# A change to a kernel

A Trainium2 kernel in raw Bass. Each change is traced through the code before it is run; then its result is given, and at the end why.

## The reference

~~~python
import numpy as np
import jax
import jax.numpy as jnp
def _softmax(x, axis=-1):
    return jax.nn.softmax(x, axis=axis)
def _gelu(x):
    return jax.nn.gelu(x, approximate=True)
def _silu(x):
    return jax.nn.silu(x)
def _sigmoid(x):
    return jax.nn.sigmoid(x)
def _layernorm(x, axis=-1, eps=1e-05):
    m = jnp.mean(x, axis=axis, keepdims=True)
    v = jnp.var(x, axis=axis, keepdims=True)
    return (x - m) / jnp.sqrt(v + eps)
def _scatter_add(tgt, idx, src, axis=0):
    return tgt.at[idx].add(src)
def _segment_sum(src, seg, n):
    return jax.ops.segment_sum(src, seg, n)
kernel_name = 'mk_flamingo_gated_d1_seqx_r8_660eb1'
def setup_inputs(seed: int=0):
    np.random.seed(seed)
    _w = jnp.asarray
    def _rec_inputs():
        import jax
        import jax.numpy as jnp
        _rk = jax.random.key(seed)
        x = -0.000125 + 0.9999 * jax.random.normal(jax.random.fold_in(_rk, 1), (2, 256, 512), jnp.float32)
        _lenS = 256 - jax.random.randint(jax.random.fold_in(_rk, 7), (2,), 0, max(1, 256 // 4) + 1, jnp.int32)
        _lenS2 = 512 - jax.random.randint(jax.random.fold_in(_rk, 8), (2,), 0, max(1, 512 // 4) + 1, jnp.int32)
        _ctx_4096P = jax.random.normal(jax.random.fold_in(_rk, 11), (2, 16, 512), jnp.float32)
        _ctx_4096c = jax.random.dirichlet(jax.random.fold_in(_rk, 511), 0.3 * jnp.ones((16,), jnp.float32), (2, 512))
        _ctx_4096t = jnp.einsum('bsk,bkd->bsd', _ctx_4096c, _ctx_4096P)
        _ctx_4096t = _ctx_4096t * jax.lax.rsqrt(jnp.mean(jnp.square(_ctx_4096t)) + 1e-12) * 0.953939
        ctx_4096 = -5.72187e-05 + 0.999849 * (_ctx_4096t + 0.3 * jax.random.normal(jax.random.fold_in(_rk, 611), (2, 512, 512), jnp.float32))
        _g = jax.random.normal(jax.random.fold_in(_rk, 9001), (2, 1), jnp.float32)
        _g = jnp.sign(_g) * jnp.maximum(jnp.abs(_g), 1.0) + (_g == 0) * 1.0
        g_xattn = _g[0]
        g_ffn = _g[1]
        return (x, ctx_4096, g_xattn, g_ffn)
    x, ctx_4096, g_xattn, g_ffn = _rec_inputs()
    def _L0_xattn_setup():
        import jax, jax.numpy as jnp
        import numpy as np
        QMIN = 0.0
        QMAX = 255.0
        def fake_quant(x, scale, zp):
            s = scale.reshape(())
            z = zp.reshape(())
            q = jnp.clip(jnp.round(x / s + z), QMIN, QMAX)
            return (q - z) * s
        key = jax.random.key(seed)
        k1, k2 = jax.random.split(key)
        B, M, K, N = (4, 256, 512, 512)
        x1 = jax.random.normal(k1, (B, M, K), dtype=jnp.float32)
        x2 = jax.random.normal(k2, (B, K, N), dtype=jnp.float32)
        x1_scale = jnp.full((1,), 8.0 / 255.0, dtype=jnp.float32)
        x1_zp = jnp.full((1,), 128.0, dtype=jnp.float32)
        x2_scale = jnp.full((1,), 8.0 / 255.0, dtype=jnp.float32)
        x2_zp = jnp.full((1,), 128.0, dtype=jnp.float32)
        return {'x1': x1, 'x2': x2, 'x1_scale': x1_scale, 'x1_zp': x1_zp, 'x2_scale': x2_scale, 'x2_zp': x2_zp}
    _L0_xattn_all = _L0_xattn_setup()
    _L0_xattn_in = {k: v for k, v in _L0_xattn_all.items() if k in ('x1_scale', 'x1_zp', 'x2_scale', 'x2_zp')}
    del _L0_xattn_all
    def _L0_ffn_setup():
        import jax, jax.numpy as jnp
        import numpy as np
        FP8_MAX = 448.0
        CHUNK = 128
        def _quant_dequant_fp8(x):
            M, K = x.shape
            C = K // CHUNK
            xr = x.reshape(M, C, CHUNK)
            amax = jnp.max(jnp.abs(xr), axis=-1, keepdims=True)
            scale = jnp.maximum(amax, 0.0001) / FP8_MAX
            q = (xr / scale).astype(jnp.float8_e4m3fn)
            deq = q.astype(jnp.float32) * scale
            return deq.reshape(M, K)
        key = jax.random.key(seed)
        k0, k1, k2, k3, k4 = jax.random.split(key, 5)
        B, L, H, I = (2, 512, 512, 1792)
        X0 = jax.random.normal(k0, (B, L, H), dtype=jnp.float32)
        W0 = (jax.random.normal(k1, (I, H), dtype=jnp.float32) * 0.02).astype(jnp.bfloat16)
        bias0 = (jax.random.normal(k2, (I,), dtype=jnp.float32) * 0.02).astype(jnp.bfloat16)
        W1 = (jax.random.normal(k3, (H, I), dtype=jnp.float32) * 0.02).astype(jnp.bfloat16)
        bias1 = (jax.random.normal(k4, (H,), dtype=jnp.float32) * 0.02).astype(jnp.bfloat16)
        return {'X0': X0, 'W0': W0, 'bias0': bias0, 'W1': W1, 'bias1': bias1}
    _L0_ffn_all = _L0_ffn_setup()
    _L0_ffn_in = {k: v for k, v in _L0_ffn_all.items() if k in ('W0', 'bias0', 'W1', 'bias1')}
    del _L0_ffn_all
    return {'x': x, 'ctx_4096': ctx_4096, 'g_xattn': g_xattn, 'g_ffn': g_ffn, 'L0_xattn_x1_scale': _L0_xattn_in['x1_scale'], 'L0_xattn_x1_zp': _L0_xattn_in['x1_zp'], 'L0_xattn_x2_scale': _L0_xattn_in['x2_scale'], 'L0_xattn_x2_zp': _L0_xattn_in['x2_zp'], 'L0_ffn_W0': _L0_ffn_in['W0'], 'L0_ffn_bias0': _L0_ffn_in['bias0'], 'L0_ffn_W1': _L0_ffn_in['W1'], 'L0_ffn_bias1': _L0_ffn_in['bias1']}
def reference(x, ctx_4096, g_xattn, g_ffn, L0_xattn_x1_scale, L0_xattn_x1_zp, L0_xattn_x2_scale, L0_xattn_x2_zp, L0_ffn_W0, L0_ffn_bias0, L0_ffn_W1, L0_ffn_bias1):
    import jax
    import jax.numpy as jnp
    def _L0_xattn_ref(x1, x2, x1_scale, x1_zp, x2_scale, x2_zp):
        import jax, jax.numpy as jnp
        import numpy as np
        QMIN = 0.0
        QMAX = 255.0
        def fake_quant(x, scale, zp):
            s = scale.reshape(())
            z = zp.reshape(())
            q = jnp.clip(jnp.round(x / s + z), QMIN, QMAX)
            return (q - z) * s
        q1 = fake_quant(x1, x1_scale, x1_zp)
        q2 = fake_quant(x2, x2_scale, x2_zp)
        return jnp.matmul(q1, q2)
    def _L0_ffn_ref(X0, W0, bias0, W1, bias1):
        import jax, jax.numpy as jnp
        import numpy as np
        FP8_MAX = 448.0
        CHUNK = 128
        def _quant_dequant_fp8(x):
            M, K = x.shape
            C = K // CHUNK
            xr = x.reshape(M, C, CHUNK)
            amax = jnp.max(jnp.abs(xr), axis=-1, keepdims=True)
            scale = jnp.maximum(amax, 0.0001) / FP8_MAX
            q = (xr / scale).astype(jnp.float8_e4m3fn)
            deq = q.astype(jnp.float32) * scale
            return deq.reshape(M, K)
        B, L, H = X0.shape
        compute_dtype = W0.dtype
        X = X0.astype(compute_dtype).astype(jnp.float32).reshape(-1, H)
        W0d = _quant_dequant_fp8(W0.astype(jnp.float32))
        W1d = _quant_dequant_fp8(W1.astype(jnp.float32))
        Xd = _quant_dequant_fp8(X)
        D = Xd @ W0d.T + bias0.astype(jnp.float32)
        D = jax.nn.gelu(D, approximate=False)
        D = D.astype(compute_dtype).astype(jnp.float32)
        Dd = _quant_dequant_fp8(D)
        E = Dd @ W1d.T + bias1.astype(jnp.float32)
        return E.astype(compute_dtype).reshape(B, L, H)
    x = x + jnp.tanh(g_xattn[0]) * _L0_xattn_ref(_layernorm(x, axis=-1), ctx_4096, L0_xattn_x1_scale, L0_xattn_x1_zp, L0_xattn_x2_scale, L0_xattn_x2_zp)
    x = x + jnp.tanh(g_ffn[0]) * _L0_ffn_ref(_layernorm(x, axis=-1), L0_ffn_W0, L0_ffn_bias0, L0_ffn_W1, L0_ffn_bias1)
    return x
_drawn_inputs = setup_inputs
def setup_inputs(seed=0):
    import zlib
    import numpy as np
    out = dict(_drawn_inputs(seed))
    spreads = {}
    factors = {'L0_ffn_W0': 4.362, 'L0_ffn_bias0': 8.0, 'L0_ffn_W1': 4.159, 'L0_ffn_bias1': 48.32}
    for name, (base, spread) in spreads.items():
        noise = np.random.default_rng([zlib.crc32(name.encode()), seed]).standard_normal(out[name].shape)
        drawn = base * np.exp(spread * noise) if base else spread * noise
        out[name] = jnp.asarray(drawn.astype(out[name].dtype))
    for name, factor in factors.items():
        out[name] = (out[name] * factor).astype(out[name].dtype)
    return out
~~~

## The kernel

This version passes the check below.

~~~python
from contextlib import ExitStack
import concourse.bass as bass
from concourse import mybir
ALU = mybir.AluOpType
ACT = mybir.ActivationFunctionType
AX = mybir.AxisListType
F32 = mybir.dt.float32
F32R = mybir.dt.float32r
BF16 = mybir.dt.bfloat16
U16 = mybir.dt.uint16
U8 = mybir.dt.uint8
I32 = mybir.dt.int32
P = 128
FP8_MAX = 448.0
AMAX_FLOOR = 1e-4
LN_EPS = 1e-5
ROOT_MAGIC = 0x5F3759DF
ROOT_STEPS = 12
UNIT = 4
BUFS = 4
YBUFS = 3
DIAGS = 6
W1_BEFORE_X = 2
SHARES = [0, 0, 0, 0, 0, 3, 3, 3, 3, 3, 3, 3, 3, 3, 3, 3, 3, 3, 3, 3, 3, 3, 3, 3, 3]
def plan(HC, IC, TT):
    half = (IC + 1) // 2 // UNIT * UNIT + (UNIT if (IC + 1) // 2 % UNIT else 0)
    parts = [(0, half), (half, IC - half)]
    w0 = [("w0", k, 0, 2 * HC) for k in range(IC // 2)]
    xg = [("x", k, 0, 2 * HC) for k in range(TT // 2)]
    w1 = [("w1", h, c, n) for h in range(HC) for c, n in parts]
    dg = [("d", i, c, n) for i in range(TT) for c, n in parts]
    groups = w0 + w1[:W1_BEFORE_X] + xg + w1[W1_BEFORE_X:] + dg
    units = []
    for kind, k, c0, n in groups:
        if kind in ("w0", "x"):
            units.append([(kind, 2 * k + r, 0, HC) for r in range(2)])
        else:
            units.append([(kind, k, c, min(UNIT, c0 + n - c)) for c in range(c0, c0 + n, UNIT)])
    return groups, units
def gated_ffn(nc, x, ctx_in, g_xattn, g_ffn, s1, z1, s2, z2, W0, bias0, W1, bias1, out):
    B, S, H = x.shape
    K = ctx_in.shape[1]
    I = W0.shape[0]
    TOK = B * S
    TT = TOK // P
    TB = S // P
    HC = H // P
    IC = I // P
    KC = K // P
    assert K == H and KC == UNIT and HC == UNIT and IC % 2 == 0 and TT % 2 == 0
    groups, units = plan(HC, IC, TT)
    G = len(groups)
    first_unit = [sum(len(u) for u in units[:g]) for g in range(G + 1)]
    X0 = next(g for g in range(G) if groups[g][0] == "x")
    D0 = next(g for g in range(G) if groups[g][0] == "d")
    XEND = X0 + TT // 2
    QW = 2 * UNIT
    INV = 1.0 / (FP8_MAX * FP8_MAX)
    COLS = [(c, min(UNIT, IC - c)) for c in range(0, IC, UNIT)]
    JOBS = [(i, c, w) for i in range(TT) for c, w in COLS]
    slots = list(range(XEND, D0))
    jobs_at = {g: [n for n in range(len(JOBS)) if n * len(slots) // len(JOBS) == g - XEND] for g in slots}
    ATT_AT = {1 + i: i for i in range(TT)}
    X1_AT = {3 + i: i for i in range(TT)}
    ROOT_AT = {3 + 1: (0, 0), 3 + 2: (0, 8), 3 + 3: (2, 0), 3 + 4: (2, 8)}
    NORM_AT = {5 + i: i for i in range(TT)}
    MOVE_AT = {n: n for n in range(TT)}
    CTX_AT = {0 + n: n for n in range(2 * B)}
    assert 3 + TT - 2 <= X0 + TT // 2 - 3
    ACT_CHUNKS = [SHARES[g] for g in range(G)]
    with ExitStack() as ctx:
        def sb(name, shape, dt):
            return ctx.enter_context(nc.sbuf_tensor(name, shape, dt))
        def sem(name):
            return ctx.enter_context(nc.semaphore(name))
        xs = sb("xs", [P, TT, H], F32)
        cs = sb("cs", [P, B, KC, H], F32)
        w0s = sb("w0s", [P, IC, H], BF16)
        w1s = sb("w1s", [P, HC, I], BF16)
        b0s = sb("b0s", [1, I], BF16)
        b1s = sb("b1s", [1, H], BF16)
        prow = sb("prow", [1, 6], F32)
        ones = sb("ones", [1, P], F32)
        ident = sb("ident", [P, P], F32)
        scale_row = sb("scale_row", [1, P], BF16)
        pc = sb("pc", [P, 6], F32)
        S1, Z1, S2, Z2, GX, GF = [pc[:, n:n + 1] for n in range(6)]
        rs = sb("rs", [P, 2], F32)
        nz = sb("nz", [P, 2], F32)
        th = sb("th", [P, 2], F32)
        ss12 = sb("ss12", [P, 1], F32)
        att_gain = sb("att_gain", [P, 1], F32)
        stats = sb("stats", [P, TT, nc.vector.BN_STATS_DIM], F32)
        mv = sb("mv", [P, TT, nc.vector.BN_AGGR_DIM], F32)
        ve = sb("ve", [P, TT], F32)
        vh = sb("vh", [P, TT], F32)
        rr = sb("rr", [P, TT], F32)
        rstd = sb("rstd", [P, TT], F32)
        nmr = sb("nmr", [P, TT], F32)
        qx_scale = sb("qx_scale", [P, TT], F32)
        qx_mean = sb("qx_mean", [P, TT], F32)
        qx_bias = sb("qx_bias", [P, TT], F32)
        ln = sb("ln", [P, TT, H], F32)
        lq = sb("lq", [P, TT, H], U8)
        cq = sb("cq", [P, B, KC, H], U8)
        q1t = sb("q1t", [P, KC, TOK], F32)
        xb = sb("xb", [P, TT, H], BF16)
        am = sb("am", [P, BUFS, QW], F32)
        amf = sb("amf", [P, BUFS, QW], F32)
        qr = sb("qr", [P, BUFS, QW], F32)
        yy = sb("yy", [P, YBUFS, QW * P], F32)
        mag = sb("mag", [P, BUFS, QW * P], BF16)
        tt = sb("tt", [P, BUFS, QW * P], BF16)
        diag = sb("diag", [P, DIAGS, UNIT, P], BF16)
        w0t = sb("w0t", [P, HC, I], F32R)
        xt = sb("xt", [P, HC, TOK], F32R)
        w1t = sb("w1t", [P, IC, H], F32R)
        dt_ = sb("dt_", [P, 2, IC, P], F32R)
        dact = w0s[:, :, :].rearrange("p t h -> p (t h)")[:, 0:TT * I].rearrange("p (i n) -> p i n", i=TT)
        assert TT * I <= IC * H
        eb = sb("eb", [P, 2, H], BF16)
        tbank = ctx.enter_context(nc.psum_tensor("tbank", [P, 2, 512], F32))
        abank = ctx.enter_context(nc.psum_tensor("abank", [P, 2, 512], F32))
        fbank = ctx.enter_context(nc.psum_tensor("fbank", [P, 2, 512], F32))
        ebank = ctx.enter_context(nc.psum_tensor("ebank", [P, 2, 512], F32))
        FBANKS = [fbank[:, 0, :], fbank[:, 1, :], abank[:, 0, :], abank[:, 1, :]]
        x_in = [sem(f"x_in{b}") for b in range(B)]
        ctx_sem = [sem(f"ctx_sem{b}") for b in range(B)]
        w0_in = [sem(f"w0_in{n}") for n in range(IC // 2)]
        w1_in = [sem(f"w1_in{h}") for h in range(HC)]
        bias_in = sem("bias_in")
        par_in = sem("par_in")
        const_ready = sem("const_ready")
        ident_step = sem("ident_step")
        par_bc = sem("par_bc")
        par_ready = sem("par_ready")
        tanh_ready = sem("tanh_ready")
        dve_step = sem("dve_step")
        qx_ready = sem("qx_ready")
        norm_ready = sem("norm_ready")
        lq_step = sem("lq_step")
        fq_ready = sem("fq_ready")
        cq_step = sem("cq_step")
        cq_ready = sem("cq_ready")
        q1_tr = sem("q1_tr")
        q1_ready = sem("q1_ready")
        att_done = sem("att_done")
        x1_ready = sem("x1_ready")
        xb_ready = sem("xb_ready")
        amax_ready = sem("amax_ready")
        scale_ready = sem("scale_ready")
        y_dve = sem("y_dve")
        y_act = sem("y_act")
        exp_ready = sem("exp_ready")
        t_ready = sem("t_ready")
        diag_ready = sem("diag_ready")
        tr_done = sem("tr_done")
        op_ready = sem("op_ready")
        f1_done = sem("f1_done")
        d_ready = sem("d_ready")
        f2_done = sem("f2_done")
        e_ready = sem("e_ready")
        res_ready = sem("res_ready")
        out_sem = sem("out_sem")
        x_d = x.rearrange("b (t p) h -> p (b t) h", p=P)
        ctx_d = ctx_in.rearrange("b (c p) n -> p b c n", p=P)
        w0_d = W0.rearrange("(t p) h -> p t h", p=P)
        w1_d = W1.rearrange("(t p) i -> p t i", p=P)
        out_d = out.rearrange("b (t p) h -> p (b t) h", p=P)
        def source(g):
            kind, k, c0, n = groups[g]
            if kind == "w0":
                return w0s[:, 2 * k:2 * k + 2, :].rearrange("p t h -> p (t h)")
            if kind == "x":
                return xb[:, 2 * k:2 * k + 2, :].rearrange("p t h -> p (t h)")
            return (w1s if kind == "w1" else dact)[:, k, c0 * P:(c0 + n) * P]
        def acts(g):
            return sum(n > 0 for n in ACT_CHUNKS[:g + 1])
        def wait_y_free(eng, g):
            if g >= YBUFS:
                eng.wait_ge(t_ready, first_unit[g - YBUFS + 1])
        def wait_mag_free(eng, g):
            if g >= BUFS:
                eng.wait_ge(tr_done, first_unit[g - BUFS + 1])
        block = ctx.enter_context(nc.Block())
        @block.sync
        def _(sp):
            sp.dma_start(w0s[:, 0:2, :], w0_d[:, 0:2, :]).then_inc(w0_in[0], 16)
            for b in range(B):
                sp.dma_start(xs[:, b * TB:(b + 1) * TB, :], x_d[:, b * TB:(b + 1) * TB, :]).then_inc(x_in[b], 16)
            for n, v in enumerate((s1, z1, s2, z2, g_xattn, g_ffn)):
                sp.dma_start(prow[:, n:n + 1], v.rearrange("(a n) -> a n", a=1)).then_inc(par_in, 16)
            for n in range(1, IC // 2):
                sp.dma_start(w0s[:, 2 * n:2 * n + 2, :], w0_d[:, 2 * n:2 * n + 2, :]).then_inc(w0_in[n], 16)
                if n <= B:
                    sp.dma_start(cs[:, n - 1], ctx_d[:, n - 1]).then_inc(ctx_sem[n - 1], 16)
            for h in range(HC):
                sp.dma_start(w1s[:, h, :], w1_d[:, h, :]).then_inc(w1_in[h], 16)
            sp.dma_start(b0s[:, :], bias0.rearrange("(a n) -> a n", a=1)).then_inc(bias_in, 16)
            sp.dma_start(b1s[:, :], bias1.rearrange("(a n) -> a n", a=1)).then_inc(bias_in, 16)
            for i in range(TT):
                sp.wait_ge(res_ready, i + 1)
                sp.dma_start(out_d[:, i, :], xs[:, i, :]).then_inc(out_sem, 16)
            sp.wait_ge(out_sem, 16 * TT)
        @block.gpsimd
        def _(pool):
            pool.memset(ones[:, :], 1.0).then_inc(const_ready, 1)
            pool.memset(scale_row[:, :], FP8_MAX * FP8_MAX).then_inc(const_ready, 1)
            pool.memset(ident[:, :], 0.0).then_inc(ident_step, 1)
            pool.wait_ge(ident_step, 1)
            pool.affine_select(out=ident[:, :], in_=ident[:, :], compare_op=ALU.not_equal, fill=1.0, base=0,
                               pattern=[[-1, P]], channel_multiplier=1).then_inc(const_ready, 1)
            def diagonals(g):
                pool.wait_ge(amax_ready, g + 1)
                c = 0
                for j, (_, _, _, w) in enumerate(units[g]):
                    u = first_unit[g] + j
                    if u >= DIAGS:
                        pool.wait_ge(tr_done, u - DIAGS + 1)
                    src = amf[:, g % BUFS, c:c + w].unsqueeze(2).broadcast_to((P, w, P))
                    pool.affine_select(out=diag[:, u % DIAGS, 0:w, :], in_=src, compare_op=ALU.is_equal, fill=0.0,
                                       base=0, pattern=[[0, w], [-1, P]], channel_multiplier=1).then_inc(diag_ready, 1)
                    c += w
            for g in range(G):
                diagonals(g)
        @block.vector
        def _(dve):
            steps = [0]
            def mark(ins):
                steps[0] += 1
                ins.then_inc(dve_step, 1)
                return steps[0]
            def chain(ins):
                dve.wait_ge(dve_step, mark(ins))
            def moments(i):
                chain(dve.bn_stats(stats[:, i, :], xs[:, i, :]))
                return mark(dve.bn_aggr(mv[:, i, :], stats[:, i, :]))
            root_at = [0]
            def root_step(tiles, n):
                a, h, r, y = ve[:, tiles], vh[:, tiles], rstd[:, tiles], rr[:, tiles]
                dve.wait_ge(dve_step, root_at[0])
                if n == 0:
                    ins = dve.tensor_scalar(a, mv[:, tiles, 1], LN_EPS, None, ALU.add)
                elif n == 1:
                    ins = dve.tensor_scalar(r.bitcast(I32), a.bitcast(I32), -0.5, float(ROOT_MAGIC), ALU.mult, ALU.add)
                elif n == 2:
                    ins = dve.tensor_scalar(h, a, -0.5, None, ALU.mult)
                elif n % 3 == 0:
                    ins = dve.tensor_tensor(y, r, r, ALU.mult)
                elif n % 3 == 1:
                    ins = dve.tensor_tensor(y, y, h, ALU.mult)
                else:
                    ins = dve.scalar_tensor_tensor(out=r, in0=y, scalar=1.5, in1=r, op0=ALU.add, op1=ALU.mult)
                root_at[0] = mark(ins)
            def minus_mean(tiles):
                dve.wait_ge(dve_step, root_at[0])
                dve.scalar_tensor_tensor(out=nmr[:, tiles], in0=mv[:, tiles, 0], scalar=-1.0, in1=rstd[:, tiles],
                                         op0=ALU.mult, op1=ALU.mult).then_inc(norm_ready, 1)
            def between(g, n):
                if g in ROOT_AT:
                    first_tile, n0 = ROOT_AT[g]
                    tiles = slice(first_tile, first_tile + 2)
                    if n0 + n < ROOT_STEPS:
                        root_step(tiles, n0 + n)
                    elif n0 + n == ROOT_STEPS:
                        minus_mean(tiles)
            at_amax = {}
            def amax(g):
                kind, k, c0, n = groups[g]
                if kind == "w0":
                    dve.wait_ge(w0_in[k], 16)
                elif kind == "x":
                    dve.wait_ge(xb_ready, 2 * k + 2)
                elif kind == "w1":
                    dve.wait_ge(w1_in[k], 16)
                else:
                    done = [m for m, (i, c, w) in enumerate(JOBS) if i == k and c < c0 + n][-1] + 1
                    dve.wait_ge(d_ready, done)
                at_amax[g] = mark(dve.tensor_reduce(am[:, g % BUFS, 0:n], source(g).rearrange("p (c e) -> p c e", e=P),
                                                    AX.X, ALU.max, apply_absolute_value=True))
            def floor_amax(g):
                n = groups[g][3]
                if g >= BUFS:
                    dve.wait_ge(diag_ready, first_unit[g - BUFS + 1])
                dve.wait_ge(dve_step, at_amax[g])
                dve.tensor_scalar(amf[:, g % BUFS, 0:n], am[:, g % BUFS, 0:n], AMAX_FLOOR, None,
                                  ALU.max).then_inc(amax_ready, 1)
            def invert(g):
                n = groups[g][3]
                dve.wait_ge(amax_ready, g + 1)
                dve.reciprocal(qr[:, g % BUFS, 0:n], amf[:, g % BUFS, 0:n]).then_inc(scale_ready, 1)
            def divide(g):
                n = groups[g][3] - ACT_CHUNKS[g]
                wait_y_free(dve, g)
                dve.wait_ge(scale_ready, g + 1)
                r = qr[:, g % BUFS, 0:n].unsqueeze(2).broadcast_to((P, n, P))
                dve.tensor_tensor(yy[:, g % YBUFS, 0:n * P].rearrange("p (c e) -> p c e", e=P),
                                  source(g)[:, 0:n * P].rearrange("p (c e) -> p c e", e=P), r,
                                  ALU.mult).then_inc(y_dve, 1)
            def mask(g):
                bits = mag[:, g % BUFS, 0:groups[g][3] * P].bitcast(U16)
                dve.wait_ge(exp_ready, g + 1)
                return mark(dve.tensor_scalar(bits, bits, 0x7F80, 0x8040, ALU.bitwise_and, ALU.bitwise_or))
            def floor(g, at):
                m = mag[:, g % BUFS, 0:groups[g][3] * P]
                dve.wait_ge(dve_step, at)
                return mark(dve.tensor_scalar(m, m, -24.0 * 2.0 ** -6, None, ALU.min))
            def add_up(g, at):
                if ACT_CHUNKS[g]:
                    dve.wait_ge(y_act, acts(g))
                wait_mag_free(dve, g)
                dve.wait_ge(dve_step, at)
                c = 0
                for j, (_, _, _, w) in enumerate(units[g]):
                    cols = slice(c * P, (c + w) * P)
                    dve.scalar_tensor_tensor(out=tt[:, g % BUFS, cols], in0=yy[:, g % YBUFS, cols], scalar=FP8_MAX,
                                             in1=mag[:, g % BUFS, cols], op0=ALU.mult,
                                             op1=ALU.subtract).then_inc(t_ready, 1)
                    c += w
                    between(g, 6 + j)
            def finish(i):
                dve.wait_ge(e_ready, i + 1)
                dve.scalar_tensor_tensor(out=xs[:, i, :], in0=eb[:, i % 2, :], scalar=th[:, 1:2], in1=xs[:, i, :],
                                         op0=ALU.mult, op1=ALU.add).then_inc(res_ready, 1)
            amax(0)
            floor_amax(0)
            invert(0)
            divide(0)
            for i in range(TT):
                dve.wait_ge(x_in[i // TB], 16)
                at = moments(i)
            dve.wait_ge(par_bc, 1)
            chain(dve.tensor_copy(pc[:, :], ebank[:, 0, 0:6]))
            dve.tensor_scalar(nz[:, 0:1], Z1, -1.0, None, ALU.mult)
            dve.tensor_scalar(nz[:, 1:2], Z2, -1.0, None, ALU.mult)
            at_rs = mark(dve.reciprocal(rs[:, 0:1], S1))
            dve.reciprocal(rs[:, 1:2], S2)
            dve.tensor_tensor(ss12[:, :], S1, S2, ALU.mult).then_inc(par_ready, 1)
            root_at[0] = at
            for n in range(ROOT_STEPS):
                root_step(slice(0, TT), n)
            dve.wait_ge(dve_step, root_at[0])
            dve.wait_ge(dve_step, at_rs)
            chain(dve.tensor_scalar(qx_scale[:, :], rstd[:, :], rs[:, 0:1], None, ALU.mult))
            chain(dve.tensor_tensor(qx_mean[:, :], mv[:, :, 0], qx_scale[:, :], ALU.mult))
            dve.tensor_scalar(qx_bias[:, :], qx_mean[:, :], -1.0, Z1, ALU.mult, ALU.add).then_inc(qx_ready, 1)
            amax(1)
            floor_amax(1)
            invert(1)
            for g in range(G):
                if g == 3:
                    dve.wait_ge(tanh_ready, 1)
                    dve.wait_ge(par_ready, 1)
                    chain(dve.tensor_tensor(att_gain[:, :], th[:, 0:1], ss12[:, :], ALU.mult))
                if g in X1_AT:
                    i = X1_AT[g]
                    dve.wait_ge(att_done, i + 1)
                    dve.scalar_tensor_tensor(out=xs[:, i, :], in0=FBANKS[i], scalar=att_gain[:, 0:1], in1=xs[:, i, :],
                                             op0=ALU.mult, op1=ALU.add).then_inc(x1_ready, 1)
                    dve.wait_ge(x1_ready, i + 1)
                    root_at[0] = moments(i)
                if g + 1 < G:
                    divide(g + 1)
                between(g, 0)
                if g + 2 < G:
                    amax(g + 2)
                between(g, 1)
                at = mask(g)
                between(g, 2)
                if g + 2 < G:
                    floor_amax(g + 2)
                between(g, 3)
                at = floor(g, at)
                between(g, 4)
                if g + 2 < G:
                    invert(g + 2)
                between(g, 5)
                add_up(g, at)
                if g >= D0 + 4 and (g - D0) % 2 == 0:
                    finish((g - D0) // 2 - 2)
            for i in range((G - 1 - D0) // 2 - 1, TT):
                finish(i)
        @block.scalar
        def _(act):
            def quant_x(i):
                act.wait_ge(qx_ready, 1)
                act.activation(lq[:, i, :], xs[:, i, :], ACT.Identity, scale=qx_scale[:, i:i + 1],
                               bias=qx_bias[:, i:i + 1]).then_inc(lq_step, 1)
            def lift_x(i):
                act.wait_ge(lq_step, i + 1)
                act.activation(ln[:, i, :], lq[:, i, :], ACT.Identity, bias=nz[:, 0:1]).then_inc(fq_ready, 1)
            def quant_ctx(n):
                b, c = n // 2, n % 2 * (KC // 2)
                part = slice(c, c + KC // 2)
                act.wait_ge(ctx_sem[b], 16)
                act.activation(cq[:, b, part], cs[:, b, part], ACT.Identity, scale=rs[:, 1:2], bias=Z2).then_inc(cq_step, 1)
                act.wait_ge(cq_step, n + 1)
                act.activation(cs[:, b, part], cq[:, b, part], ACT.Identity, bias=nz[:, 1:2]).then_inc(cq_ready, 1)
            def move_q1(i):
                act.wait_ge(q1_tr, i + 1)
                act.activation(q1t[:, :, i * P:(i + 1) * P], FBANKS[i].rearrange("p (c t) -> p c t", c=KC),
                               ACT.Copy).then_inc(q1_ready, 1)
            def normalise(i):
                act.wait_ge(norm_ready, i // 2 + 1)
                act.activation(xb[:, i, :], xs[:, i, :], ACT.Identity, scale=rstd[:, i:i + 1],
                               bias=nmr[:, i:i + 1]).then_inc(xb_ready, 1)
            def divide(g):
                n = groups[g][3]
                act.wait_ge(scale_ready, g + 1)
                wait_y_free(act, g)
                src = source(g)
                for c in range(n - ACT_CHUNKS[g], n):
                    ins = act.activation(yy[:, g % YBUFS, c * P:(c + 1) * P], src[:, c * P:(c + 1) * P], ACT.Copy,
                                         scale=qr[:, g % BUFS, c:c + 1])
                ins.then_inc(y_act, 1)
            def exponent(g):
                n = groups[g][3] * P
                if ACT_CHUNKS[g]:
                    act.wait_ge(y_act, acts(g))
                act.wait_ge(y_dve, g + 1)
                wait_mag_free(act, g)
                act.activation(mag[:, g % BUFS, 0:n], yy[:, g % YBUFS, 0:n], ACT.Copy,
                               scale=16.0 * FP8_MAX).then_inc(exp_ready, 1)
            def move(g):
                for j, (kind, k, c, w) in enumerate(units[g]):
                    u = first_unit[g] + j
                    act.wait_ge(tr_done, u + 1)
                    src = tbank[:, u % 2, 0:w * P].rearrange("p (c t) -> p c t", c=w)
                    if kind == "w0":
                        dst = w0t[:, :, k * P:(k + 1) * P]
                    elif kind == "x":
                        dst = xt[:, :, k * P:(k + 1) * P]
                    elif kind == "w1":
                        dst = w1t[:, c:c + w, k * P:(k + 1) * P]
                    else:
                        if k >= 2:
                            act.wait_ge(f2_done, k - 1)
                        dst = dt_[:, k % 2, c:c + w, :]
                    act.activation(dst, src, ACT.Copy).then_inc(op_ready, 1)
            def gelu(n):
                i, c, w = JOBS[n]
                act.wait_ge(f1_done, n + 1)
                act.activation(dact[:, i, c * P:(c + w) * P], FBANKS[n % 4][:, 0:w * P], ACT.Gelu,
                               scale=INV).then_inc(d_ready, 1)
            def second(i):
                act.wait_ge(f2_done, i + 1)
                if i >= 2:
                    act.wait_ge(res_ready, i - 1)
                act.activation(eb[:, i % 2, :], ebank[:, i % 2, :], ACT.Copy, scale=INV).then_inc(e_ready, 1)
            if ACT_CHUNKS[0]:
                divide(0)
            exponent(0)
            act.wait_ge(par_ready, 1)
            act.activation(th[:, :], pc[:, 4:6], ACT.Tanh).then_inc(tanh_ready, 1)
            for i in range(TT):
                quant_x(i)
                if i:
                    lift_x(i - 1)
            lift_x(TT - 1)
            for g in range(G + 1):
                if g + 1 < G:
                    if ACT_CHUNKS[g + 1]:
                        divide(g + 1)
                    exponent(g + 1)
                if g >= 1:
                    move(g - 1)
                    for n in jobs_at.get(g - 1, ()):
                        gelu(n)
                if g in MOVE_AT:
                    move_q1(MOVE_AT[g])
                if g in CTX_AT:
                    quant_ctx(CTX_AT[g])
                if g in NORM_AT:
                    normalise(NORM_AT[g])
                if g >= D0 + 3 and (g - D0) % 2 == 1:
                    second((g - D0) // 2 - 1)
            for i in range((G - D0 - 1) // 2, TT):
                second(i)
        @block.tensor
        def _(pe):
            pe.wait_ge(par_in, 6 * 16)
            pe.wait_ge(const_ready, 3)
            pe.matmul(ebank[:, 0, 0:6], ones[:, :], prow[:, :], start=True, stop=True).then_inc(par_bc, 1)
            def turn_q1(i):
                pe.wait_ge(fq_ready, i + 1)
                for c in range(KC):
                    last = pe.transpose(FBANKS[i][:, c * P:(c + 1) * P], ln[:, i, c * P:(c + 1) * P], ident[:, :])
                last.then_inc(q1_tr, 1)
            def attend(i):
                pe.wait_ge(q1_ready, i + 1)
                pe.wait_ge(cq_ready, 2 * (i // TB) + 2)
                for c in range(KC):
                    last = pe.matmul(FBANKS[i], q1t[:, c, i * P:(i + 1) * P], cs[:, i // TB, c, :],
                                     start=(c == 0), stop=(c == KC - 1))
                last.then_inc(att_done, 1)
            def turn(g):
                q = g % BUFS
                c0 = 0
                for j, (_, _, _, w) in enumerate(units[g]):
                    u = first_unit[g] + j
                    pe.wait_ge(t_ready, u + 1)
                    pe.wait_ge(diag_ready, u + 1)
                    if u >= 2:
                        pe.wait_ge(op_ready, u - 1)
                    for c in range(w):
                        dst = tbank[:, u % 2, c * P:(c + 1) * P]
                        cols = slice((c0 + c) * P, (c0 + c + 1) * P)
                        pe.matmul(dst, tt[:, q, cols], diag[:, u % DIAGS, c, :], start=True, stop=False)
                        last = pe.matmul(dst, mag[:, q, cols], diag[:, u % DIAGS, c, :], start=False, stop=True)
                    last.then_inc(tr_done, 1)
                    c0 += w
            def first(n):
                i, c0, w = JOBS[n]
                if n < 4:
                    pe.wait_ge(x1_ready, n + 1)
                else:
                    pe.wait_ge(d_ready, n - 3)
                bank = FBANKS[n % 4][:, 0:w * P]
                pe.matmul(bank, scale_row[:, :], b0s[:, c0 * P:(c0 + w) * P], start=True, stop=False)
                for c in range(HC):
                    last = pe.matmul(bank, xt[:, c, i * P:(i + 1) * P], w0t[:, c, c0 * P:(c0 + w) * P],
                                     start=False, stop=(c == HC - 1))
                last.then_inc(f1_done, 1)
            def second(g):
                _, i, c0, n = groups[g]
                bank = ebank[:, i % 2, :]
                if c0 == 0:
                    if i >= 2:
                        pe.wait_ge(e_ready, i - 1)
                    pe.matmul(bank, scale_row[:, :], b1s[:, :], start=True, stop=False)
                for j, (_, _, c1, w) in enumerate(units[g]):
                    pe.wait_ge(op_ready, first_unit[g] + j + 1)
                    for c in range(c1, c1 + w):
                        last = pe.matmul(bank, dt_[:, i % 2, c, :], w1t[:, c, :], start=False, stop=(c == IC - 1))
                if c0 + n == IC:
                    last.then_inc(f2_done, 1)
            for i in range(TT):
                turn_q1(i)
            for g in range(G):
                turn(g)
                if g in ATT_AT:
                    attend(ATT_AT[g])
                if g == XEND:
                    pe.wait_ge(bias_in, 2 * 16)
                    pe.wait_ge(op_ready, first_unit[XEND])
                for n in jobs_at.get(g, ()):
                    first(n)
                if g > D0:
                    second(g - 1)
            second(G - 1)
_INS = ['x', 'ctx_4096', 'g_xattn', 'g_ffn', 'L0_xattn_x1_scale', 'L0_xattn_x1_zp', 'L0_xattn_x2_scale',
        'L0_xattn_x2_zp', 'L0_ffn_W0', 'L0_ffn_bias0', 'L0_ffn_W1', 'L0_ffn_bias1']
def kernel(**inputs):
    import numpy as _np
    import concourse.bacc as _bacc
    from concourse import mybir as _mybir
    from concourse.bass_utils import run_bass_kernel_spmd as _run
    nc = _bacc.Bacc("TRN2", target_bir_lowering=False, num_devices=1)
    arrays, args = {}, []
    for name in _INS:
        a = _np.ascontiguousarray(inputs[name])
        arrays[f"in_{name}"] = a
        args.append(nc.dram_tensor(f"in_{name}", a.shape, _mybir.dt.from_np(a.dtype), kind="ExternalInput").ap())
    o = nc.dram_tensor("out_0", inputs["x"].shape, _mybir.dt.float32, kind="ExternalOutput").ap()
    gated_ffn(nc, *args, o)
    r = _run(nc, [arrays], core_ids=[0])
    return r.results[0]["out_0"]
~~~

## The check

Each version is built for the chip and then run in the instruction-level simulator with its race detector on. The run must end, and the outputs must be finite and agree with the reference within bounds. A version can fail by a data race, a semaphore race, a deadlock, NaN or inf, wrong values, a read of memory that it has not written, or a refusal by the build. The simulator fills memory that was never written with NaN and refuses most reads of bytes that still belong to an earlier tile. The race detector takes semaphore waits and drains, with what follows from them, as order. Queue order serves between TensorE's matmuls and transposes, except in the row-tile case below; on another engine it does not order a compute instruction's write after an earlier compute instruction's read, whatever the distance. It also counts as data races, when nothing orders them, two engines on one PSUM bank and 32-partition quadrant, reads included; two matmuls from different row tiles of one tiling mode into one bank and quadrant; and two Pool instructions in which different Q7 cores both read or both write the same 16 partitions, the cores being counted from each operand's start partition. A wait on an engine's compute instruction covers its earlier compute instructions. Most reads of SBUF or PSUM bytes last written under another tensor's name are refused, padding included.

## Change 1, to the kernel above

~~~diff
--- before.py
+++ after.py
@@ -20,8 +20,8 @@
 BUFS = 4
 YBUFS = 3
 DIAGS = 6
-W1_BEFORE_X = 2
-SHARES = [0, 0, 0, 0, 0, 3, 3, 3, 3, 3, 3, 3, 3, 3, 3, 3, 3, 3, 3, 3, 3, 3, 3, 3, 3]
+W1_BEFORE_X = 4
+SHARES = [0, 0, 0, 0, 0, 4, 4, 4, 3, 3, 5, 5, 3, 3, 3, 3, 3, 3, 3, 3, 3, 3, 3, 3, 3, 3, 3, 3, 3, 3, 3, 3, 3, 3, 3, 3, 3, 3, 3, 3, 3, 3]
 def plan(HC, IC, TT):
     half = (IC + 1) // 2 // UNIT * UNIT + (UNIT if (IC + 1) // 2 % UNIT else 0)
     parts = [(0, half), (half, IC - half)]
@@ -61,12 +61,12 @@
     slots = list(range(XEND, D0))
     jobs_at = {g: [n for n in range(len(JOBS)) if n * len(slots) // len(JOBS) == g - XEND] for g in slots}
     ATT_AT = {1 + i: i for i in range(TT)}
-    X1_AT = {3 + i: i for i in range(TT)}
-    ROOT_AT = {3 + 1: (0, 0), 3 + 2: (0, 8), 3 + 3: (2, 0), 3 + 4: (2, 8)}
-    NORM_AT = {5 + i: i for i in range(TT)}
+    X1_AT = {5 + i: i for i in range(TT)}
+    ROOT_AT = {5 + 1: (0, 0), 5 + 2: (0, 8), 5 + 3: (2, 0), 5 + 4: (2, 8)}
+    NORM_AT = {7 + i: i for i in range(TT)}
     MOVE_AT = {n: n for n in range(TT)}
-    CTX_AT = {0 + n: n for n in range(2 * B)}
-    assert 3 + TT - 2 <= X0 + TT // 2 - 3
+    CTX_AT = {0 + n - 1: n for n in range(1, 2 * B)}
+    assert 5 + TT - 2 <= X0 + TT // 2 - 3
     ACT_CHUNKS = [SHARES[g] for g in range(G)]
     with ExitStack() as ctx:
         def sb(name, shape, dt):
@@ -190,10 +190,12 @@
                 sp.dma_start(xs[:, b * TB:(b + 1) * TB, :], x_d[:, b * TB:(b + 1) * TB, :]).then_inc(x_in[b], 16)
             for n, v in enumerate((s1, z1, s2, z2, g_xattn, g_ffn)):
                 sp.dma_start(prow[:, n:n + 1], v.rearrange("(a n) -> a n", a=1)).then_inc(par_in, 16)
+            sp.dma_start(cs[:, 0], ctx_d[:, 0]).then_inc(ctx_sem[0], 16)
             for n in range(1, IC // 2):
                 sp.dma_start(w0s[:, 2 * n:2 * n + 2, :], w0_d[:, 2 * n:2 * n + 2, :]).then_inc(w0_in[n], 16)
-                if n <= B:
-                    sp.dma_start(cs[:, n - 1], ctx_d[:, n - 1]).then_inc(ctx_sem[n - 1], 16)
+                if n == 2:
+                    for b in range(1, B):
+                        sp.dma_start(cs[:, b], ctx_d[:, b]).then_inc(ctx_sem[b], 16)
             for h in range(HC):
                 sp.dma_start(w1s[:, h, :], w1_d[:, h, :]).then_inc(w1_in[h], 16)
             sp.dma_start(b0s[:, :], bias0.rearrange("(a n) -> a n", a=1)).then_inc(bias_in, 16)
@@ -348,7 +350,15 @@
             floor_amax(1)
             invert(1)
             for g in range(G):
-                if g == 3:
+                if g + 1 < G:
+                    divide(g + 1)
+                between(g, 0)
+                if g + 2 < G:
+                    amax(g + 2)
+                between(g, 1)
+                at = mask(g)
+                between(g, 2)
+                if g == 5:
                     dve.wait_ge(tanh_ready, 1)
                     dve.wait_ge(par_ready, 1)
                     chain(dve.tensor_tensor(att_gain[:, :], th[:, 0:1], ss12[:, :], ALU.mult))
@@ -359,14 +369,6 @@
                                              op0=ALU.mult, op1=ALU.add).then_inc(x1_ready, 1)
                     dve.wait_ge(x1_ready, i + 1)
                     root_at[0] = moments(i)
-                if g + 1 < G:
-                    divide(g + 1)
-                between(g, 0)
-                if g + 2 < G:
-                    amax(g + 2)
-                between(g, 1)
-                at = mask(g)
-                between(g, 2)
                 if g + 2 < G:
                     floor_amax(g + 2)
                 between(g, 3)
@@ -452,6 +454,7 @@
             exponent(0)
             act.wait_ge(par_ready, 1)
             act.activation(th[:, :], pc[:, 4:6], ACT.Tanh).then_inc(tanh_ready, 1)
+            quant_ctx(0)
             for i in range(TT):
                 quant_x(i)
                 if i:
~~~

### Trace

1. Hunks in order.
 - `W1_BEFORE_X` goes from 2 to 4, and `SHARES` is rewritten with 42 entries. This touches group order, `yy`, `qr` and `y_act`.
 - `X1_AT`, `ROOT_AT` and `NORM_AT` move two groups later, `CTX_AT` becomes n-1 for n in 1..3, and the assert follows. Touched: `xs`, `mv`, `ve`, `rstd`, `nmr`, `xb`, `cs`, `cq`.
 - SP: the `cs[:, 0]` load goes before the loop, and `cs[:, 1]` is issued at n == 2. Touched: `ctx_sem`.
 - DVE: `divide(g+1)`, `between(g,0)`, `amax(g+2)`, `between(g,1)`, `mask(g)` and `between(g,2)` now precede the `att_gain`/X1/`moments` block, whose gain test becomes `g == 5`.
 - ACT: `quant_ctx(0)` goes into the preamble.

2. Constants. TT=4, TB=2, HC=4, IC=14, KC=4, `half`=8. Groups: w0 at 0..6, w1 at 7..10, x at 11..12, w1 at 13..16, d at 17..24. So G=25, X0=11, XEND=13, D0=17. Every group has two units, so `first_unit[g]`=2g. The assert reads 7 <= 10 and holds. `SHARES[g]` covers 25 groups.

3. Do the new shares leave DVE an empty operand, or break the `yy` split? g=5,6,7 have n=8 and share 4. g=8 has n=6 and share 3. g=10 has n=6 and share 5, leaving one DVE chunk. g=11 has n=8 and share 5, leaving three. None is zero. DVE writes columns `0:n*P` and ACT the rest. Both call `wait_y_free`, and `add_up` waits `y_act` at `acts(g)`, which is 1 at g=5 and 4 at g=8. `invert(g)` reuses the `qr` slot of g-4 only after `add_up(g-4)` waited for ACT's reads. Closed.

4. Context path. `quant_ctx(0)` stands after `act.wait_ge(par_ready, 1)`. That increment is on the `ss12` instruction, behind the writes of `rs`, `nz` and `pc`, and the check lets such a wait cover earlier instructions of the engine. Its data waits on `ctx_sem[0]` at 16. The calls remain in order 0, 1, 2, 3 (preamble, then ACT trips 0, 1, 2), so `cq_step` at n+1 names the right one. `attend(0)` at PE trip 1 needs `cq_ready` 2, given at ACT trip 0. `attend(2)` at PE trip 3 needs 4, given at ACT trip 2. No cycle.

5. Slots. `slots` is 13..16, so `jobs_at` holds four jobs each: 0..3, 4..7, 8..11, 12..15. Can this deadlock?
 - `first(4)` at PE trip 14 waits `d_ready` 1, from `gelu(0)` in ACT trip 14 after `move(13)`.
 - ACT trip 14 first needs `y_dve` 16, from `divide(15)` in DVE trip 14. DVE's first block on `d_ready` is `amax(17)` in trip 15, needing 2, and `divide(16)` precedes it.
 - `amax(19)` in DVE trip 17 needs 6, from ACT trip 15. `amax(23)` in trip 21 needs 14, from ACT trip 17. Each follows.
 - Banks are protected by `d_ready` n-3 and, for n<4, by `x1_ready` n+1. `gelu` overwrites `w0s` only after `f1_done`, which follows `op_ready` 26, so all w0 units have been moved. Closed.

6. Normalisation waits. `norm_ready` 1 comes in DVE trip 7 at `between(7,4)`, since n0+n = 8+4 = 12. `normalise(0)` is in ACT trip 7 after `exponent(8)`, which needs `divide(8)` at the start of DVE trip 7. `amax(11)` in DVE trip 9 needs `xb_ready` 2, from ACT trips 7 and 8. `amax(12)` in DVE trip 10 needs 4. `normalise(3)` is in ACT trip 10 behind `exponent(11)`, and `divide(11)` precedes `amax(12)` in DVE trip 10. No deadlock.

7. The DVE reorder. `ROOT_AT[6]` is (0, 0) with `tiles = slice(0, 2)`, so the root needs the moments of tiles 0 and 1 of the updated `xs`. `X1_AT` gives tile 0 at g=5 and tile 1 at g=6. Does `moments(1)` run before `root_step(slice(0,2), 0)`?
 Trip 6 in the new order is:
 - `divide(7)`.
 - `between(6,0)`: step 0, `a = mv[:, tiles, 1] + LN_EPS`.
 - `amax(8)`.
 - `between(6,1)`: step 1, the initial guess.
 - `mask(6)`.
 - `between(6,2)`: step 2, `h = -0.5 a`.
 - Only then the X1 update of `xs[:, 1, :]` and `root_at[0] = moments(1)`.

 Step 0 therefore reads `mv[:, 1, 1]` as the preamble's `moments(1)` left it, the variance of the original x. The old order ran X1 and `moments` at the top of the trip, before `between(g,0)`.

8. Is that stale value corrected later? Only n == 0 reads the variance. Steps 3..11 use `rr`, `vh` and `rstd`, so they converge to 1/sqrt(old variance + eps) for tile 1. `minus_mean` in trip 7 reads `mv[:, tiles, 0]`, the new mean, with this old `rstd`. Trip 8 repeats it: `ROOT_AT[8]` is (2, 0) over tiles 2 and 3, while `X1_AT[8]` is tile 3, after `between(8,2)`. Tiles 0 and 2 had their moments in trips 5 and 7, so they are right. Tiles 1 and 3 are wrong on every schedule.

9. Would the race detector object first? Step 0 is marked on `dve_step`, and step 1 waits on that mark. `moments(1)` first chains `bn_stats`, a wait on a later mark, before `bn_aggr` writes `mv[:, 1, :]`, so the write is ordered after step 0's read. Step 3 waits the later `moments(1)` mark, which covers step 2. The update of `xs` waits `att_done`, and `bn_stats` waits `x1_ready`. `at` from `mask` is untouched by the X1 block, and `floor` waits on it. The stale bytes were written, under the same name, so no unwritten read arises.

10. Size of the error. Original x has variance about 1. x1 adds tanh(g), of magnitude at least 0.76, times a sum of 512 products of roughly unit values, so its standard deviation is above 10. `rstd` near 1 in place of below 0.1 makes `xb` in tiles 1 and 3 more than ten times too large. The quantisation scale follows amax, so values stay finite, but the GELU input and the FFN term grow by a like factor. That term should be a few units and becomes tens, beside x1 of similar size. Half the token rows are wrong, far past rounding.

11. Forecast. Groups, shares, context loads, job slots and waits close without a cycle or a race. The one fault is certain: the root of a tile pair starts before the second tile's new moments. It stays ordered and finite, so it should show as wrong values.

Verdict before the run: it gives wrong values (chance of passing: 3 in 100).

### Result

The version gave wrong values.

~~~text
output 0 (2, 256, 512): relative error 2.983e+00 (under 2e-2 is asked for); farthest at (1, 153, 237): -385.8606872558594 for -35.01325988769531
~~~

## Trying a fix

Steps 7 and 8 found this. The farthest element, (1, 153, 237), is row 153 of batch 1, which is tile 3, the second tile of `ROOT_AT[8]`; -385.86 against -35.01 fits step 10's oversized FFN term. The repair must run `moments(1)` and `moments(3)` before their pairs' step 0.

~~~diff
--- before.py
+++ after.py
@@ -62,5 +62,5 @@
     jobs_at = {g: [n for n in range(len(JOBS)) if n * len(slots) // len(JOBS) == g - XEND] for g in slots}
     ATT_AT = {1 + i: i for i in range(TT)}
-    X1_AT = {5 + i: i for i in range(TT)}
+    X1_AT = {4 + i: i for i in range(TT)}
     ROOT_AT = {5 + 1: (0, 0), 5 + 2: (0, 8), 5 + 3: (2, 0), 5 + 4: (2, 8)}
     NORM_AT = {7 + i: i for i in range(TT)}
@@ -359,5 +359,5 @@
                 at = mask(g)
                 between(g, 2)
-                if g == 5:
+                if g == 4:
                     dve.wait_ge(tanh_ready, 1)
                     dve.wait_ge(par_ready, 1)
~~~

Tiles 0 to 3 now get their moments in trips 4 to 7, so the roots of trips 6 and 8 read fresh variances; `att_gain` moves along to trip 4. `attend(3)` in PE trip 4 needs only DVE trip 4, ahead of X1 in trip 7, so no cycle appears. `moments(2)` and `moments(3)` fall inside the first pair's root but touch other columns, and the later mark covers the earlier step. An untraced fault elsewhere is the small remaining risk. Chance of passing: 94 in 100.

The patched version passed the check.

The run confirms the cure: both tile pairs start their root from new moments. One trip of the change's two-trip delay of X1 and `att_gain` is given up; the DVE reorder stays. Neither edit was tested alone, and the patched version was not run on a chip. The forecast's "only DVE trip 4" counts DVE trips alone: `attend(3)` also waits for `q1_ready` 4 and `cq_ready` 4, from ACT trips 3 and 2, which need no later DVE trip.

## Why change 1 failed

The rule is the code's: a value read before its producer is issued is the old one, and a wait on an earlier mark cannot make it new. In the first passing kernel the X1 block stood at the top of the trip, before slot 0, so the second tile's moments preceded step 0 even within one trip. The wrong order is in the DVE program itself, so a chip would give wrong values too; not run.

The trace in hindsight. Step 7 decided the case: slots 0, 1 and 2 precede the X1 block in trip 6. Step 8 rightly extended it to tile 3 and left tiles 0 and 2 right, though the message shows only one element. The finite result agrees with step 10, but its "tens" is too low for the farthest element, which is off by about 351. The failing run ended with no race reported, which agrees with steps 3 to 6 and 9. The patched version keeps the groups, shares, context loads and job slots that steps 2 to 5 closed.

To carry over. When a block that produces a value is moved within a software-pipelined trip, check every reader of that value that the move passes: where the bytes were already written under the same name and the producer's write is ordered after the read, a consumer that now stands before the producer on the same engine silently reads the previous value, even though all its semaphore waits are met.
